# A change to a kernel

A Trainium2 kernel in raw Bass. Each change is traced through the code before it is run; then its result is given, and at the end why.

## The inputs

The reference program's inputs, by name, type and shape:

~~~text
L0_attn_base: bfloat16 [8, 512, 256]
L0_attn_Wq: bfloat16 [256, 256]
L0_attn_bq: bfloat16 [256]
L0_attn_Wk: bfloat16 [256, 256]
L0_attn_bk: bfloat16 [256]
L0_attn_Wv: bfloat16 [256, 256]
L0_attn_bv: bfloat16 [256]
L0_attn_Wo: bfloat16 [256, 256]
L0_attn_bo: bfloat16 [256]
L0_ffn_gate_w: float32 [8, 256]
L0_ffn_gate_b: float32 [8]
L0_ffn_w1: bfloat16 [8, 176, 256]
L0_ffn_w2: bfloat16 [8, 256, 176]
L0_ffn_w3: bfloat16 [8, 176, 256]
L0_ffn_sw1: bfloat16 [176, 256]
L0_ffn_sw2: bfloat16 [256, 176]
L0_ffn_sw3: bfloat16 [176, 256]
L1_attn_W_in: float32 [1280, 256]
L1_attn_W_dt: float32 [512, 128]
L1_attn_b_dt: float32 [512]
L1_attn_conv_w: float32 [512, 1, 4]
L1_attn_conv_b: float32 [512]
L1_attn_A_log: float32 [512, 16]
L1_attn_D_param: float32 [512]
L1_attn_W_out: float32 [256, 512]
L1_ffn_W_fc: float32 [1024, 256]
L1_ffn_W_proj: float32 [256, 1024]
~~~

## The kernel

This version passes the check below. Parts that the changes do not touch are left out, as marked.

~~~python
from contextlib import ExitStack
import concourse.bass as bass
from concourse import mybir
F32 = mybir.dt.float32
BF16 = mybir.dt.bfloat16
ALU = mybir.AluOpType
ACT = mybir.ActivationFunctionType
AX = mybir.AxisListType
P = 128
NBATCH = 8
T = 512
NT = T // P
D = 256
KD = D // P
HEADS = 2
ATTN_SCALE = 0.08837890625
NEXP = 8
INTER = 176
ROUTED = NEXP * INTER
HID = ROUTED + INTER
MCH = (HID + P - 1) // P
RCH = ROUTED // P
LASTM = HID - (MCH - 1) * P
DIN = 512
CT = DIN // P
NST = 16
NXB = 4
TAPS = 4
FF = 1024
FM = FF // P
GROUP = 64
PER = 64
FPER = 2 * PER
BPER = 3 * PER
WPER = 4 * PER
WSTEP = WPER // (MCH + RCH)
LN_EPS = 1e-5
F32_EPS = 1.1920929e-07
ZC, XC, BC, CC, DC = 0, 512, 1024, 1088, 1600
WCOLS = 1728
class Seq:
    def __init__(self, n, reg=None, unit=PER):
        self.n, self.reg, self.par, self.unit = n, reg, n % 2, unit
    def count(self, per, c):
        if self.reg is None:
            return self.n * per + c
        return (self.reg if per == self.unit else self.reg * (per // self.unit)) + (self.n * per + c)
def is_seq(s, n):
    return s.reg is None and s.n == n
def wait(eng, sem, value):
    if not (isinstance(value, int) and value <= 0):
        eng.wait_ge(sem, value)
def counted(eng, value):
    return value if isinstance(value, int) else eng.to_reg(value)
def rounds_norm(site, add=None):
    r = [[("V", (site, "stats"))], [("V", (site, "aggr"))], [("V", (site, "eps"))],
         [("G", (site, "rstd"))], [("V", (site, "apply"))]]
    if add:
        r.append([(add, (site, "add"))])
    return r
def rounds_norm_bf16(site, add=None):
    r = [[("V", (site, "stats"))], [("V", (site, "aggr"))], [("V", (site, "round"))], [("V", (site, "eps16"))],
         [("G", (site, "root"))], [("V", (site, "center"))], [("V", (site, "inverse"))], [("V", (site, "divide"))]]
    if add:
        r.append([(add, (site, "add"))])
    return r
def pipelined(stages, items):
    placed = [(st[2] if len(st) > 2 else d, st[0], st[1]) for d, st in enumerate(stages)]
    depth = max(d for d, _, _ in placed)
    return [[(e, (name, i - d)) for d, e, name in reversed(placed) if 0 <= i - d < items]
            for i in range(items + depth)]
def front_rounds():
# ... lines 73 to 81 left out
    r += [[(e, (name, i + 2)) for e, (name, i) in rnd] for rnd in later]
    r += [[("P", ("pv", 1))], [("A", ("pv_out", 1))], [("P", "wo")], [("A", "wo_out")], [("V", "wo_bias")],
          [("V", "wo_relu")]]
    r += rounds_norm_bf16("a", "V") + rounds_norm_bf16("y")
    r += [[("P", "y_turn")], [("A", "y_turned")], [("P", "gate")], [("A", "gate_abs")], [("A", "gate_exp")],
          [("A", "gate_log"), ("V", "gate_round")], [("V", "gate_rest")], [("V", "gate_log1p")],
          [("V", "gate_sum")], [("G", "gate_root")], [("V", "gate_bias")], [("V", "gate_gt")], [("V", "gate_eq")],
          [("V", "gate_low")], [("V", "gate_or")], [("V", "gate_rank")], [("V", "gate_pick")], [("V", "cw_hi")],
          [("V", "cw_rest")], [("V", "cw_mid")], [("V", "cw_lo")], [("P", "cw_turn")], [("A", "cw_turned")]]
    moe = pipelined([("P", "up", 0), ("A", "tanh", 1), ("P", "weigh", 1), ("V", "gated", 2)], MCH)
    r += [[(e, st) for e, st in rnd if not (st[0] == "weigh" and st[1] >= RCH)] for rnd in moe]
    r += [[("P", ("down", t))] for t in range(NT)] + rounds_norm("m", "V") + rounds_norm("h")
    r += [[("P", "h_turn")], [("A", "h_turned")], [("P", "dt"), ("P", "bm")], [("A", "dt_out"), ("V", "b_hi")],
          [("V", "b_rest")], [("V", "b_mid")], [("V", "b_lo")], [("P", "b_turn")], [("A", "b_turned")]]
    r += pipelined([("P", "c"), ("A", "c_out"), ("S", "c_store")], CT)
    r += pipelined([("P", "x"), ("A", "x_out"), ("V", "conv"), ("A", "x_tanh"), ("V", "u")], CT)
    r += pipelined([("P", "d"), ("A", "d_abs"), ("A", "d_exp"), ("A", "d_log"), ("V", "d_round"), ("G", "d_fix"),
                    ("G", "d_sum"), ("G", "delta"), ("G", "du")], CT)
    return r
def back_rounds():
    r = pipelined([("P", "z"), ("A", "z_tanh"), ("V", "z_silu"), ("G", "gated_y")], CT)
    r += [[("P", ("wout", t))] for t in range(NT)] + rounds_norm("w", "G") + rounds_norm("f")
    r += [[("P", "f_turn")], [("A", "f_turned")]]
    r += pipelined([("P", "fc"), ("A", "relu"), ("A", "square"), ("G", "fourth"), ("P", "ms")], FM)
    r += [[("P", ("proj", t))] for t in range(NT)] + [[("V", "rms_eps")], [("G", "rms")], [("V", ("o", "stats"))], [("V", ("o", "aggr"))],
          [("V", "o_r2")], [("V", "o_var")], [("V", ("o", "eps"))], [("G", ("o", "rstd"))], [("V", "o_scale")],
          [("V", ("o", "apply"))], [("G", ("o", "add"))], [("S", "store")]]
    return r
def quant_rounds():
    r = []
    for w in range(2):
        r += [[(e, (n, w))] for e, n in (("S", "load"), ("V", "cast"), ("V", "abs"), ("V", "sum"), ("V", "mean"),
                                         ("V", "clip"), ("V", "above"), ("V", "below"), ("V", "plus"), ("V", "minus"),
                                         ("V", "sign"), ("V", "scale"), ("P", "turn"), ("A", "turned"))]
    return r
FRONT, BACK, QUANT = front_rounds(), back_rounds(), quant_rounds()
COST = {
    "x_turn": 8, "x_turned": 13, "qk": 12, "v": 12, "qk_out": 13, "v_out": 12, "scores": 7, "raw": 13, "exp": 14,
    "turn": 8, "turned": 13, "pv": 12, "pv_out": 8, "wo": 12, "wo_out": 12, "y_turn": 8, "y_turned": 13, "gate": 15,
    "gate_abs": 6, "gate_exp": 5, "gate_log": 5, "gate_root": 58, "cw_turn": 6, "cw_turned": 5, "up": 12, "tanh": 8, "weigh": 7,
    "down": 14, "h_turn": 8, "h_turned": 13, "dt": 15, "dt_out": 7, "bm": 28, "b_turn": 9, "b_turned": 12, "c": 15,
    "c_out": 8, "c_store": 20, "x": 16, "x_out": 8, "x_tanh": 8, "d": 12, "d_abs": 12, "d_exp": 8, "d_log": 8,
    "d_fix": 15, "d_sum": 15, "delta": 15, "du": 15, "rstd": 10, "root": 10,
    "z": 15, "z_tanh": 8, "gated_y": 15, "wout": 17, "add": 26, "f_turn": 20, "f_turned": 13, "fc": 21, "relu": 8,
    "square": 8, "fourth": 15, "ms": 12, "proj": 35, "rms": 10, "store": 5, "load": 60,
}
OWN = 3
def cost(rnd):
    def of(step):
        name = step if isinstance(step, str) else step[1] if isinstance(step[1], str) else step[0]
        return COST.get(name, OWN)
    return max([OWN] + [sum(of(step) for e, step in rnd if e == engine) for engine in "PAGS"])
def places(rounds):
    at = {}
    for r in rounds:
        for e, step in r:
            at.setdefault(e, {})[step] = len(at.get(e, {})) + 1
    return at
FRONT_AT, BACK_AT, QUANT_AT = places(FRONT), places(BACK), places(QUANT)
assert all(len(at) <= FPER for at in FRONT_AT.values()) and all(len(at) <= PER for at in BACK_AT.values())
def sandwich(nc, base, wqT, bq, wkT, b_k, wvT, bv, woT, bo, gateT, gate_b, w1T, w3T, w2T, winT, wdtT, b_dt,
             conv_w, conv_b, a_log, d_param, woutT, w_fc, w_proj, ident, tri, sel_e, sel_n, out):
    c_rows = nc.dram_tensor("c_rows", [2, CT, P, T], F32).ap()
    ctx = ExitStack()
    with ctx:
        def sb(name, shape, dt=F32):
            return ctx.enter_context(nc.sbuf_tensor(name, shape, dt))
        def sem(name):
            return ctx.enter_context(nc.semaphore(name))
# ... lines 151 to 165 left out
        idf = sb("idf", [P, P])
# ... lines 167 to 170 left out
        b2 = sb("b2", [P, CT])
# ... lines 172 to 176 left out
        half = sb("half", [P, NT * NEXP])
# ... lines 178 to 181 left out
        xT = sb("xT", [P, KD, T], BF16)
        x1 = sb("x1", [P, NT, D], BF16)
        x2 = sb("x2", [P, 2, NT, D], BF16)
        hT = sb("hT", [P, 2, KD, T], BF16)
        b_rows = sb("b_rows", [P, 2, 2, T], BF16)
        u, delta, du = (sb(n, [P, CT + 1, T]) for n in ("u", "delta", "du"))
        NCB, NDA, NDB, NS, NP = 2, 4, 2, 3, 3
        c_all = sb("c_all", [P, NCB, 4, T])
        decay = sb("decay", [P, NDA, T])
        drive = sb("drive", [P, NDB, T])
        state = sb("state", [P, NS, T])
        prod = sb("prod", [P, NP, T])
        yd = sb("yd", [P, CT, T])
        arena = sb("arena", [P, 8704])
        def view(at, shape, dt=F32):
            n = 1
            for s in shape:
                n *= s
            words = n if dt == F32 else n // 2
            v = arena[:, at:at + words]
            if dt != F32:
                v = v.bitcast(dt)
            if len(shape) == 1:
                return v
            names = "abcd"[:len(shape)]
            return v.rearrange(f"p ({' '.join(names)}) -> p {' '.join(names)}", **dict(zip(names[1:], shape[1:])))
# ... lines 208 to 220 left out
        dtl = view(0, [T])
        bp = view(512, [NT, 2, 2, 64], BF16)
        br = view(1024, [NT, 64])
        cs = view(1280, [2, T])
        xc = view(2304, [2, T])
        xt = view(7424, [2, T])
        d_rl = view(3328, [2, T])
        d_t = view(4352, [2, T])
        d_l = view(5376, [2, T])
        d_q = view(6400, [2, T])
        tn = view(0, [NT, D])
        x3 = view(1024, [NT, D])
        x3T = view(2048, [KD, T])
        rl = view(3072, [T])
        h4 = view(3584, [2, T])
        hf = view(4608, [FM, T])
# ... lines 237 to 256 left out
        g_ab, g_rl, g_t, g_l, g_q, g_c, g_s, g_sp, g_sc, g_bi, g_rk, cw = (
            sb(f"g{i}", [P, NT, NEXP]) for i in range(12))
# ... lines 259 to 263 left out
        ps_b = ctx.enter_context(nc.psum_tensor("ps_b", [P, 2, T], F32))
        ps_y = ctx.enter_context(nc.psum_tensor("ps_y", [P, T], F32))
        ps_x = ctx.enter_context(nc.psum_tensor("ps_x", [P, 5, T], F32))
        def xb(i):
            return ps_x[:, i, :].bitcast(BF16)
        front = {e: sem(f"front_{n}_done") for e, n in zip("PAVG", ("pe", "act", "dve", "pool"))}
# ... lines 270 to 272 left out
        out_stored = sem("out_stored")
        b_spread = sem("b_spread")
        driven = sem("driven")
        decayed = sem("decayed")
        scanned = sem("scanned")
        multiplied = sem("multiplied")
        reduced = sem("reduced")
        y_taken = sem("y_taken")
        c_spread = [sem(f"c_spread{i}") for i in range(4)]
        weighted = sem("weighted")
        tapped = sem("tapped")
        w_first = sem("w_first")
        w_moe = sem("w_moe")
# ... lines 286 to 293 left out
        FIRST_N, MOE_N, SSM_N = 14, 4, 5
        def fr(s, e, step):
            return s.count(FPER, FRONT_AT[e][step])
        def bk(s, e, step):
            return s.count(BPER, BACK_AT[e][step])
        def slot(s, ct):
            return ct if ct < CT - 1 else CT - 1 + s.par
        def last_inc(at, e, step, ins, sems, per):
            n = len(at[e])
            ins.then_inc(sems[e], per - n + 1 if at[e][step] == n else 1)
        def f_done(e, step, ins):
            last_inc(FRONT_AT, e, step, ins, front, FPER)
        def b_done(e, step, ins):
            last_inc(BACK_AT, e, step, ins, back, BPER)
        def norm_stats(eng, site, src):
            for t in range(NT):
                ins = nc.vector.bn_stats(st6[site][:, t, :], src(t))
            return ins
        def norm_aggr(site):
            for t in range(NT):
                ins = nc.vector.bn_aggr(mv[site][:, t, :], st6[site][:, t, :])
            return ins
        def norm_eps(site):
            return nc.vector.tensor_scalar(ve[site][:], mv[site][:, :, 1], LN_EPS, None, ALU.add)
        def norm_rstd(site):
            return nc.gpsimd.tensor_tensor(rs[site][:], ve[site][:], mhalf[:], ALU.pow)
        def norm_apply(site, dst, src, scale=None):
            scale = rs[site] if scale is None else scale
            for t in range(NT):
                ins = nc.vector.tensor_scalar(dst(t), src(t), mv[site][:, t, 0:1], scale[:, t:t + 1],
                                              ALU.subtract, ALU.mult)
            return ins
        def turn_bf16(dst_bank, src):
            for k in range(KD):
                for t in range(NT):
                    ins = nc.tensor.transpose(xb(dst_bank)[:, k * T + t * P:k * T + (t + 1) * P],
                                              src[:, t, k * P:(k + 1) * P], idb[:])
            return ins
        def project(dst, lo, n, rhs):
            i = 0
            for part in range(3):
                for k in range(KD):
                    ins = nc.tensor.matmul(dst, win[:, k, part, lo:lo + n], rhs[:, k, :],
                                           start=(i == 0), stop=(i == 5))
                    i += 1
            return ins
# ... lines 340 to 477 left out
        def back_pe(eng, s, step):
# ... lines 479 to 485 left out
            elif name == "wout":
                eng.wait_ge(back["G"], bk(s, "G", ("gated_y", CT - 1)))
                t = i
                o = ps_x[:, t // 2, (t % 2) * D:(t % 2 + 1) * D]
# ... lines 490 to 513 left out
                o = ps_x[:, 2 + t // 2, (t % 2) * D:(t % 2 + 1) * D]
                for m in range(FM):
                    ins = nc.tensor.matmul(o, hf[:, m, t * P:(t + 1) * P], pjT[:, m, :],
                                           start=(m == 0), stop=(m == FM - 1))
            b_done("P", step, ins)
        def scan_pe(eng, s, j, part):
            n = j + 1
            if part == 0 and 0 <= n < PER:
                if n == 0:
                    eng.wait_ge(front["A"], fr(s, "A", "b_turned"))
                wait(eng, driven, s.count(PER, n - 1))
                ct, st = n // NST, n % NST
                lo = 64 * (ct % 2)
                nc.tensor.matmul(ps_b[:, n % 2, :], sel_b[lo:lo + 48, st, :], b_rows[lo:lo + 48, s.par, ct // 2, :],
                                 start=True, stop=True).then_inc(b_spread, 1)
            n = j - 3
            if part == 1 and 0 <= n < PER:
                if n % NST == 0:
                    wait(eng, y_taken, s.count(PER, n))
                eng.wait_ge(multiplied, s.count(PER, n + 1))
                nc.tensor.matmul(ps_y[:], idf[:], prod[:, n % NP, :], start=(n % NST == 0),
                                 stop=(n % NST == NST - 1)).then_inc(reduced, 1)
        def front_act(eng, s, step):
            name = step[0] if isinstance(step, tuple) else step
            i = step[1] if isinstance(step, tuple) else 0
            act = nc.scalar.activation
            if name == "x_turned":
                eng.wait_ge(front["P"], fr(s, "P", "x_turn"))
                ins = nc.scalar.copy(xT[:], xb(0))
            elif name == "qk_out":
                if i == 0:
                    wait(eng, back["G"], s.count(BPER, -BPER) if s.reg is not None or s.n >= 2 else 0)
                    wait(eng, out_stored, s.count(PER, -PER) if s.reg is not None or s.n >= 2 else 0)
                eng.wait_ge(front["P"], fr(s, "P", ("qk", i)))
                nc.scalar.copy(qT[:, i, :], ps_x[:, 1 + 2 * i, :])
# ... lines 549 to 597 left out
            elif name == "h_turned":
                eng.wait_ge(front["P"], fr(s, "P", "h_turn"))
                wait(eng, back["P"], s.count(BPER, BACK_AT["P"][("z", CT - 1)] - 2 * BPER))
                ins = nc.scalar.copy(hT[:, s.par], xb(2))
            elif name == "dt_out":
                eng.wait_ge(front["P"], fr(s, "P", "dt"))
                ins = nc.scalar.copy(dtl, ps_x[:, 3, :])
            elif name == "b_turned":
                eng.wait_ge(front["P"], fr(s, "P", "b_turn"))
                wait(eng, b_spread, s.count(PER, -PER))
                ins = nc.scalar.copy(b_rows[:, s.par], xb(0))
            elif name == "c_out":
                eng.wait_ge(front["P"], fr(s, "P", ("c", i)))
                wait(eng, c_stored[i % 2], s.count(PER, 32 * (i // 2)))
                ins = nc.scalar.copy(cs[:, i % 2, :], ps_x[:, 1 + i % 2, :])
            elif name == "x_out":
# ... lines 614 to 621 left out
            elif name == "x_tanh":
                eng.wait_ge(front["V"], fr(s, "V", ("conv", i)))
                if i >= 2:
                    eng.wait_ge(front["V"], fr(s, "V", ("u", i - 2)))
                ins = act(xt[:, i % 2, :], xc[:, i % 2, :], ACT.Tanh, scale=0.5)
            elif name == "d_abs":
                eng.wait_ge(front["P"], fr(s, "P", ("d", i)))
                if i >= 2:
                    eng.wait_ge(front["G"], fr(s, "G", ("delta", i - 2)))
                    eng.wait_ge(front["A"], fr(s, "A", ("d_exp", i - 2)))
                act(d_q[:, i % 2, :], ps_x[:, i % 2, :], ACT.Abs, bias=b2[:, i:i + 1])
                ins = act(d_rl[:, i % 2, :], ps_x[:, i % 2, :], ACT.Relu, bias=b2[:, i:i + 1])
            elif name == "d_exp":
                eng.wait_ge(front["A"], fr(s, "A", ("d_abs", i)))
                ins = act(d_t[:, i % 2, :], d_q[:, i % 2, :], ACT.Exp, scale=-1.0)
            elif name == "d_log":
                eng.wait_ge(front["A"], fr(s, "A", ("d_exp", i)))
                ins = act(d_l[:, i % 2, :], d_t[:, i % 2, :], ACT.Ln, bias=1.0)
            f_done("A", step, ins)
        def free_slot(eng, s, ct):
            back_by = 1 if ct < CT - 1 else 2
            wait(eng, y_taken, s.count(PER, NST * (ct + 1) - back_by * PER))
        def back_act(eng, s, step):
            name = step[0] if isinstance(step, tuple) else step
# ... lines 646 to 663 left out
            b_done("A", step, ins)
        def scan_act(eng, s, j, part):
            n = j + 1
            if part == 0 and 0 <= n < PER:
                ct, st = n // NST, n % NST
                if st == 0:
                    eng.wait_ge(front["G"], fr(s, "G", ("delta", ct)))
                if n == 0 and is_seq(s, 0):
                    eng.wait_ge(ready_in, 1)
                wait(eng, scanned, s.count(PER, n - NDA + 1))
                nc.scalar.activation(decay[:, n % NDA, :], delta[:, slot(s, ct), :], ACT.Exp,
                                     scale=a_neg[:, ct, st:st + 1]).then_inc(decayed, 1)
        def front_dve(eng, s, step):
# ... lines 677 to 747 left out
            elif name == "max":
                eng.wait_ge(front["V"], fr(s, "V", ("scale", i)))
                ins = nc.vector.tensor_reduce(mx[:, i, :], ee[:, i % 2], AX.X, ALU.max)
            elif name == "shift":
# ... lines 752 to 764 left out
            elif name == "gate_round":
                eng.wait_ge(front["A"], fr(s, "A", "gate_exp"))
                ins = ts(g_q[:], g_t[:], 1.0, -1.0, ALU.add, ALU.add)
            elif name == "gate_rest":
                eng.wait_ge(front["V"], fr(s, "V", "gate_round"))
                ins = tt(g_c[:], g_t[:], g_q[:], ALU.subtract)
            elif name == "gate_log1p":
                eng.wait_ge(front["V"], fr(s, "V", "gate_rest"))
                eng.wait_ge(front["A"], fr(s, "A", "gate_log"))
                ins = tt(g_s[:], g_c[:], g_l[:], ALU.add)
            elif name == "gate_sum":
                eng.wait_ge(front["V"], fr(s, "V", "gate_log1p"))
                ins = tt(g_sp[:], g_s[:], g_rl[:], ALU.add)
            elif name == "gate_bias":
                eng.wait_ge(front["G"], fr(s, "G", "gate_root"))
                ins = tt(g_bi[:], g_sc[:], gb[:].rearrange("p (o e) -> p o e", o=1).broadcast_to([P, NT, NEXP]), ALU.add)
            elif name in ("gate_gt", "gate_eq"):
                eng.wait_ge(front["V"], fr(s, "V", "gate_bias"))
                sj = g_bi[:].rearrange("p t (o j) -> p t o j", o=1).broadcast_to([P, NT, NEXP, NEXP])
                si = g_bi[:].rearrange("p t (i o) -> p t i o", o=1).broadcast_to([P, NT, NEXP, NEXP])
                dst, op = (g_gt, ALU.is_gt) if name == "gate_gt" else (g_eq, ALU.is_equal)
                ins = tt(dst, sj, si, op)
            elif name == "gate_low":
                eng.wait_ge(front["V"], fr(s, "V", "gate_eq"))
                ins = tt(g_eq, g_eq, triu[:].rearrange("p (o i) j -> p o i j", o=1).broadcast_to([P, NT, NEXP, NEXP]),
                         ALU.mult)
# ... lines 791 to 811 left out
            elif name == "gated":
                eng.wait_ge(front["A"], fr(s, "A", ("tanh", i)))
                eng.wait_ge(front["P"], fr(s, "P", ("weigh", i) if i < RCH else ("up", i)))
                m = LASTM if i == MCH - 1 else P
# ... lines 816 to 841 left out
            elif name == "conv":
                eng.wait_ge(front["A"], fr(s, "A", ("x_out", i)))
                for back_by in range(1, TAPS):
                    dst = xc[:, i % 2, back_by:T]
                    ins = stt(dst, ps_x[:, 3 + i % 2, 0:T - back_by], cw4[:, i, TAPS - 1 - back_by:TAPS - back_by],
                              dst, ALU.mult, ALU.add)
                    if back_by < TAPS - 1:
                        k = (TAPS - 2) * i + back_by
                        ins.then_inc(tapped, 1 if k < CT * (TAPS - 2) else PER - k + 1)
                        eng.wait_ge(tapped, s.count(PER, k))
            elif name == "u":
                eng.wait_ge(front["A"], fr(s, "A", ("x_tanh", i)))
                free_slot(eng, s, i)
                ins = stt(u[:, slot(s, i), :], xt[:, i % 2, :], 1.0, xc[:, i % 2, :], ALU.add, ALU.mult)
            elif name == "d_round":
                eng.wait_ge(front["A"], fr(s, "A", ("d_exp", i)))
                ins = ts(d_q[:, i % 2, :], d_t[:, i % 2, :], 1.0, -1.0, ALU.add, ALU.add)
            f_done("V", step, ins)
        def b_psum():
            return ps_x[:, 4, 0:NT * 64].rearrange("p (t a b n) -> p t a b n", t=NT, a=2, b=2)
        def b_part(part):
            return bp[:, :, :, :, part * NST:(part + 1) * NST]
        def back_dve(eng, s, step):
# ... lines 865 to 910 left out
        def scan_dve(eng, s, j, part):
            if part == 0 and 0 <= j < PER:
                ct = j // NST
                if j % NST == 0:
                    eng.wait_ge(front["G"], fr(s, "G", ("du", ct)))
                eng.wait_ge(b_spread, s.count(PER, j + 1))
                wait(eng, scanned, s.count(PER, j + 1 - NDB))
                nc.vector.tensor_tensor(drive[:, j % NDB, :], du[:, slot(s, ct), :], ps_b[:, j % 2, :],
                                        ALU.mult).then_inc(driven, 1)
            n = j - 1
            if part == 1 and 0 <= n < PER:
                eng.wait_ge(decayed, s.count(PER, n + 1))
                eng.wait_ge(driven, s.count(PER, n + 1))
                wait(eng, multiplied, s.count(PER, n + 1 - NS))
                nc.vector.tensor_tensor_scan(state[:, n % NS, :], decay[:, n % NDA, :], drive[:, n % NDB, :], 0.0,
                                             ALU.mult, ALU.add).then_inc(scanned, 1)
            n = j - 2
            if part == 2 and 0 <= n < PER:
                quad = n // 4
                if n % 4 == 0:
                    eng.wait_ge(c_spread[quad % 4], s.count(PER, 16 * (quad // 4 + 1)))
                eng.wait_ge(scanned, s.count(PER, n + 1))
                wait(eng, reduced, s.count(PER, n + 1 - NP))
                nc.vector.tensor_tensor(prod[:, n % NP, :], state[:, n % NS, :], c_all[:, quad % NCB, n % 4, :],
                                        ALU.mult).then_inc(multiplied, 1)
            n = j - 3
            if part == 2 and 0 <= n < PER and n % NST == NST - 1:
                ct = n // NST
                eng.wait_ge(reduced, s.count(PER, n + 1))
                if ct == 0 and (s.reg is not None or s.n > 0):
                    eng.wait_ge(back["P"], s.count(BPER, BACK_AT["P"][("wout", NT - 1)] - BPER))
                nc.vector.scalar_tensor_tensor(yd[:, ct, :], u[:, slot(s, ct), :], dpar[:, ct:ct + 1], ps_y[:],
                                               ALU.mult, ALU.add).then_inc(y_taken, NST)
        def front_pool(eng, s, step):
            name = step[0] if isinstance(step, tuple) else step
            i = step[1] if isinstance(step, tuple) else 0
            tt = nc.gpsimd.tensor_tensor
            if i == "rstd":
                eng.wait_ge(front["V"], fr(s, "V", (name, "eps")))
                ins = norm_rstd(name)
            elif i == "root":
                eng.wait_ge(front["V"], fr(s, "V", (name, "eps16")))
                ins = tt(sd[name][:], vb[name][:], hf4[:], ALU.pow)
            elif name == "gate_root":
                eng.wait_ge(front["V"], fr(s, "V", "gate_sum"))
                ins = tt(g_sc[:].rearrange("p t e -> p (t e)"), g_sp[:].rearrange("p t e -> p (t e)"), half[:], ALU.pow)
            elif name == "d_fix":
                eng.wait_ge(front["V"], fr(s, "V", ("d_round", i)))
                ins = tt(d_q[:, i % 2, :], d_t[:, i % 2, :], d_q[:, i % 2, :], ALU.subtract)
            elif name == "d_sum":
                eng.wait_ge(front["G"], fr(s, "G", ("d_fix", i)))
                eng.wait_ge(front["A"], fr(s, "A", ("d_log", i)))
                ins = tt(d_l[:, i % 2, :], d_l[:, i % 2, :], d_q[:, i % 2, :], ALU.add)
            elif name == "delta":
                eng.wait_ge(front["G"], fr(s, "G", ("d_sum", i)))
                free_slot(eng, s, i)
                ins = tt(delta[:, slot(s, i), :], d_l[:, i % 2, :], d_rl[:, i % 2, :], ALU.add)
            elif name == "du":
                eng.wait_ge(front["G"], fr(s, "G", ("delta", i)))
                eng.wait_ge(front["V"], fr(s, "V", ("u", i)))
                ins = tt(du[:, slot(s, i), :], delta[:, slot(s, i), :], u[:, slot(s, i), :], ALU.mult)
            f_done("G", step, ins)
        def back_pool(eng, s, step):
            name = step[0] if isinstance(step, tuple) else step
            i = step[1] if isinstance(step, tuple) else 0
# ... lines 976 to 979 left out
            elif name == "gated_y":
                eng.wait_ge(back["V"], bk(s, "V", ("z_silu", i)))
                eng.wait_ge(y_taken, s.count(PER, NST * (i + 1)))
                ins = tt(yd[:, i, :], yd[:, i, :], zs[:, i, :], ALU.mult)
            elif name == "w":
# ... lines 985 to 1003 left out
        def seq_rows(ap, s):
            i = s.n if s.reg is None else s.reg + s.n
            return ap[bass.ds(i, 1)].rearrange("o (t p) d -> p (o t) d", p=P)
        def load_x(eng, s):
            wait(eng, front["V"], s.count(FPER, FRONT_AT["V"][("a", "add")] - FPER))
            eng.dma_start(x_in[:], seq_rows(base, s)).then_inc(x_loaded, PER)
        def front_sync(eng, s, step):
            i = step[1]
            eng.wait_ge(front["A"], fr(s, "A", ("c_out", i)))
            if i == 0:
                wait(eng, multiplied, s.count(PER, -PER))
            eng.dma_start(c_rows[s.par, i], cs[:, i % 2, :]).then_inc(c_stored[i % 2], 32)
        def back_sync(eng, s, step):
            eng.wait_ge(back["G"], bk(s, "G", ("o", "add")))
            eng.dma_start(seq_rows(out, s), x3).then_inc(out_stored, PER)
        def scan_sync(eng, s, j, part):
            quads = [] if part > 0 else [0, 1] if j == -1 else ([j // 4 + 1] if j > 0 and j % 4 == 0 and j // 4 + 1 < NST else [])
            for q in quads:
                stored = counted(eng, s.count(PER, PER)) if q == 0 else None
                used = counted(eng, s.count(PER, 4 * (q - NCB + 1)))
                if q == 0:
                    for k in range(2):
                        eng.wait_ge(c_stored[k], stored)
                wait(eng, multiplied, used)
                rows = c_rows[s.par, q // 4].rearrange("(g k n o) t -> k g o n t", g=8, k=4, o=1)[q % 4]
                eng.dma_start(c_all[:, q % NCB], rows.broadcast_to([8, NST, 4, T])).then_inc(c_spread[q % 4], 16)
        def groups(v):
            return v.rearrange("p (g n) -> p g n", n=GROUP)
        def spread32(v):
            return v[:].rearrange("p (g o) -> p g o", o=1).broadcast_to([P, 32, GROUP])
        def quant_step(e, eng, step):
            name, w = step
            ts, tt = nc.vector.tensor_scalar, nc.vector.tensor_tensor
            def own(prev):
                eng.wait_ge(quant["V"], QUANT_AT["V"][(prev, w)])
# ... lines 1039 to 1086 left out
            elif name == "turn":
                eng.wait_ge(quant["V"], QUANT_AT["V"][("scale", w)])
                if w == 0:
                    eng.wait_ge(front["A"], FPER)
# ... lines 1091 to 1100 left out
                    ins = nc.scalar.copy(fcT[:].rearrange("p k f -> p (k f)"),
                                         ps_x[:, 0:2, :].rearrange("p a b -> p (a b)").bitcast(BF16))
                else:
                    for c in range(2):
                        ins = nc.scalar.copy(pjT[:, :, c * P:(c + 1) * P], xb(c).rearrange("p (m d) -> p m d", m=FM))
            ins.then_inc(quant[e], 1)
        STEPS = range(-1, PER + 3)
        def front_alone(e, eng, fn, s):
            for rnd in FRONT:
                for who, step in rnd:
                    if who == e:
                        fn(eng, s, step)
        def back_alone(e, eng, fn, s):
            for rnd in BACK:
                for who, step in rnd:
                    if who == e:
                        fn(eng, s, step)
        def iteration(e, eng, fns, s, first=False, last=False):
# ... lines 1119 to 1126 left out
            for k, at in enumerate(slots):
                if scan_fn is not None:
                    scan_fn(eng, s, STEPS[k // 3], k % 3)
                for kind, rnd in at:
                    for who, step in rnd:
# ... lines 1132 to 1137 left out
                        else:
                            front_fn(eng, after, step)
        def program(e, eng, fns):
            front_alone(e, eng, fns[1], Seq(0))
            iteration(e, eng, fns, Seq(0), first=True)
            with eng.Fori(0, PER * (NBATCH - 2), 2 * PER) as reg:
                iteration(e, eng, fns, Seq(1, reg))
                iteration(e, eng, fns, Seq(2, reg))
            iteration(e, eng, fns, Seq(NBATCH - 1), last=True)
            back_alone(e, eng, fns[2], Seq(NBATCH - 1))
        block = ctx.enter_context(nc.Block())
        @block.sync
        def _(sp):
            sp.dma_start(x_in[:], seq_rows(base, Seq(0))).then_inc(x_loaded, PER)
            kp = lambda a: a.rearrange("(k p) n -> p k n", p=P)
            col = lambda a: a.rearrange("(t p) -> p t", p=P)
            with nc.allow_non_contiguous_dma("small columns"):
                for dst, src in ((idf[:], ident), (wq[:], kp(wqT)), (wk[:], kp(wkT)), (wv[:], kp(wvT)), (wo[:], kp(woT)),
                                 (bqk[:, 0, :], col(bq)), (bqk[:, 1, :], col(b_k)),
                                 (bvo[:, 0, :], bv.rearrange("(o d) -> o d", o=1).broadcast_to([P, D])),
                                 (bvo[:, 1, :], bo.rearrange("(o d) -> o d", o=1).broadcast_to([P, D])),
                                 (wg_f[:], kp(gateT)), (gb[:], gate_b.rearrange("(o d) -> o d", o=1).broadcast_to([P, NEXP])),
                                 (triu[:].rearrange("p a b -> p (a b)"), tri.broadcast_to([P, NEXP * NEXP])),
                                 (sel_cw[:], sel_e), (sel_b[:].rearrange("p a b -> p (a b)"), sel_n)):
                    sp.dma_start(dst, src).then_inc(w_first, 16)
                sp.dma_start(win_f, kp(winT)).then_inc(w_in, 16)
                sp.dma_start(a_in[:], a_log.rearrange("(t p) n -> p t n", p=P)).then_inc(w_in, 16)
                sp.dma_start(b2[:], col(b_dt)).then_inc(w_in, 16)
                for dst, src in ((w1[:], kp(w1T)), (w3[:], kp(w3T)),
                                 (w2[:, 0:MCH - 1, :], w2T[0:(MCH - 1) * P, :].rearrange("(m p) d -> p m d", p=P)),
                                 (w2[0:LASTM, MCH - 1, :], w2T[(MCH - 1) * P:, :])):
                    sp.dma_start(dst, src).then_inc(w_moe, 16)
                for dst, src in ((wdt[:], wdtT), (cw4[:], conv_w.rearrange("(t p) k -> p t k", p=P)), (cb[:], col(conv_b)),
                                 (dpar[:], col(d_param)), (wout[:], woutT.rearrange("(t p) d -> p t d", p=P))):
                    sp.dma_start(dst, src).then_inc(w_ssm, 16)
            front_alone("S", sp, front_sync, Seq(0))
            load_x(sp, Seq(1))
            iteration("S", sp, (scan_sync, front_sync, back_sync), Seq(0), first=True)
            with sp.Fori(0, NBATCH - 3, 2) as reg:
                for n in (1, 2):
                    load_x(sp, Seq(n + 1, reg, 1))
                    iteration("S", sp, (scan_sync, front_sync, back_sync), Seq(n, reg, 1))
            iteration("S", sp, (scan_sync, front_sync, back_sync), Seq(NBATCH - 1), last=True)
            back_alone("S", sp, back_sync, Seq(NBATCH - 1))
            sp.wait_ge(out_stored, PER * NBATCH)
        @block.tensor
        def _(pe):
            program("P", pe, (scan_pe, front_pe, back_pe))
        @block.scalar
        def _(act):
            nc.scalar.preload_act_table_set("exp_and_others")
            act.wait_ge(w_in, 48)
            nc.scalar.activation(a_in[:], a_in[:], ACT.Exp).then_inc(ready_a, 1)
            program("A", act, (scan_act, front_act, back_act))
        @block.gpsimd
        def _(pool):
            program("G", pool, (None, front_pool, back_pool))
        @block.vector
        def _(dve):
            linked = [0]
            def link(ins):
                linked[0] += 1
                ins.then_inc(prep_link, 1)
                dve.wait_ge(prep_link, linked[0])
            tt, copy = nc.vector.tensor_tensor, nc.vector.tensor_copy
            nc.vector.memset(half[:], 0.5)
            nc.vector.memset(mhalf[:], -0.5)
            nc.vector.memset(hf4[:], 0.5)
            nc.vector.memset(ones_f[:], 1.0)
            dve.wait_ge(w_first, 16 * FIRST_N)
            copy(idb[:], idf[:])
            copy(bqk_f[:], bqk[:])
            link(copy(wg[:, :, 0, :], wg_f[:]))
            link(tt(wg_r[:], wg_f[:], wg[:, :, 0, :], ALU.subtract))
            link(copy(wg[:, :, 1, :], wg_r[:]))
            tt(wg[:, :, 2, :], wg_r[:], wg[:, :, 1, :], ALU.subtract).then_inc(ready_first, 1)
            dve.wait_ge(w_ssm, 16 * SSM_N)
            nc.vector.tensor_scalar(dpar[:], dpar[:], 0.5, None, ALU.mult)
            nc.vector.tensor_scalar(wout[:].rearrange("p c d -> p (c d)"), wout[:].rearrange("p c d -> p (c d)"), 0.5, None,
                                    ALU.mult)
            dve.wait_ge(w_in, 48)
            dve.wait_ge(ready_a, 1)
            nc.vector.tensor_scalar(a_neg[:], a_in[:], -1.0, None, ALU.mult)
            link(nc.vector.tensor_scalar(b2[:], b2[:], 2.0, None, ALU.mult))
            parts = lambda k, part: ((win[:, k, part, 0:DIN], slice(0, DIN)), (win[:, k, part, BC:WCOLS], slice(576, 1280)),
                                     (win[:, k, part, XC:XC + DIN].rearrange("p (a r n) -> p a r n", a=NXB, n=NST)[:, :, 0],
                                      slice(512, 576)))
            def staged(buf, k, cols):
                v = buf[:, k, cols]
                return v.rearrange("p (a n) -> p a n", n=NST) if cols == slice(512, 576) else v
            for part in range(3):
                for k in range(KD):
                    if part < 2:
                        for dst, cols in parts(k, part):
                            last = copy(dst, staged(win_f if part == 0 else win_r, k, cols))
                    else:
                        for (dst, cols), (mid, _) in zip(parts(k, 2), parts(k, 1)):
                            last = tt(dst, staged(win_r, k, cols), mid, ALU.subtract)
                link(last)
                if part == 0:
                    for k in range(KD):
                        for hi, cols in parts(k, 0):
                            last = tt(staged(win_r, k, cols), staged(win_f, k, cols), hi, ALU.subtract)
                    link(last)
            for part in range(3):
                for k in range(KD):
                    v = win[:, k, part, XC:XC + DIN].rearrange("p (a r n) -> p a r n", a=NXB, n=NST)
                    for r in range(1, DIN // (NXB * NST)):
                        last = copy(v[:, :, r], v[:, :, 0])
            last.then_inc(ready_in, 1)
            program("V", dve, (scan_dve, front_dve, back_dve))
def kernel(**inputs):
# ... lines 1250 to 1278 left out
    args = [nc.dram_tensor(k, a.shape, mybir.dt.from_np(a.dtype), kind="ExternalInput").ap() for k, a in arrays.items()]
    args.append(nc.dram_tensor("out_0", (NBATCH, T, D), F32, kind="ExternalOutput").ap())
# ... lines 1281 to 1284 left out
~~~

## The check

Each version is built for the chip and then run in the instruction-level simulator with its race detector on. The run must end, and the outputs must be finite and agree with the reference within bounds. A version can fail by a data race, a semaphore race, a deadlock, NaN or inf, wrong values, a read of memory that it has not written, or a refusal by the build. The simulator fills memory that was never written with NaN and refuses most reads of bytes that still belong to an earlier tile. The race detector takes semaphore waits and drains, with what follows from them, as order. Queue order serves between TensorE's matmuls and transposes, except in the row-tile case below; on another engine it does not order a compute instruction's write after an earlier compute instruction's read, whatever the distance. It also counts as data races, when nothing orders them, two engines on one PSUM bank and 32-partition quadrant, reads included; two matmuls from different row tiles of one tiling mode into one bank and quadrant; and two Pool instructions in which different Q7 cores both read or both write the same 16 partitions, the cores being counted from each operand's start partition. A wait on an engine's compute instruction covers its earlier compute instructions. Most reads of SBUF or PSUM bytes last written under another tensor's name are refused, padding included.

## Change 1, to the kernel above

~~~diff
--- before.py
+++ after.py
@@ -25,6 +25,7 @@
 CT = DIN // P
 NST = 16
 NXB = 4
+PE_PART = 2
 TAPS = 4
 FF = 1024
 FM = FF // P
@@ -85,7 +86,7 @@
     r += rounds_norm_bf16("a", "V") + rounds_norm_bf16("y")
     r += [[("P", "y_turn")], [("A", "y_turned")], [("P", "gate")], [("A", "gate_abs")], [("A", "gate_exp")],
           [("A", "gate_log"), ("V", "gate_round")], [("V", "gate_rest")], [("V", "gate_log1p")],
-          [("V", "gate_sum")], [("G", "gate_root")], [("V", "gate_bias")], [("V", "gate_gt")], [("V", "gate_eq")],
+          [("V", "gate_sum")]] + [[("G", ("gate_root", t))] for t in range(NT)] + [[("V", "gate_bias")], [("V", "gate_gt")], [("V", "gate_eq")],
           [("V", "gate_low")], [("V", "gate_or")], [("V", "gate_rank")], [("V", "gate_pick")], [("V", "cw_hi")],
           [("V", "cw_rest")], [("V", "cw_mid")], [("V", "cw_lo")], [("P", "cw_turn")], [("A", "cw_turned")]]
     moe = pipelined([("P", "up", 0), ("A", "tanh", 1), ("P", "weigh", 1), ("V", "gated", 2)], MCH)
@@ -118,7 +119,7 @@
 COST = {
     "x_turn": 8, "x_turned": 13, "qk": 12, "v": 12, "qk_out": 13, "v_out": 12, "scores": 7, "raw": 13, "exp": 14,
     "turn": 8, "turned": 13, "pv": 12, "pv_out": 8, "wo": 12, "wo_out": 12, "y_turn": 8, "y_turned": 13, "gate": 15,
-    "gate_abs": 6, "gate_exp": 5, "gate_log": 5, "gate_root": 58, "cw_turn": 6, "cw_turned": 5, "up": 12, "tanh": 8, "weigh": 7,
+    "gate_abs": 6, "gate_exp": 5, "gate_log": 5, "gate_root": 15, "cw_turn": 6, "cw_turned": 5, "up": 12, "tanh": 8, "weigh": 7,
     "down": 14, "h_turn": 8, "h_turned": 13, "dt": 15, "dt_out": 7, "bm": 28, "b_turn": 9, "b_turned": 12, "c": 15,
     "c_out": 8, "c_store": 20, "x": 16, "x_out": 8, "x_tanh": 8, "d": 12, "d_abs": 12, "d_exp": 8, "d_log": 8,
     "d_fix": 15, "d_sum": 15, "delta": 15, "du": 15, "rstd": 10, "root": 10,
@@ -185,12 +186,13 @@
         hT = sb("hT", [P, 2, KD, T], BF16)
         b_rows = sb("b_rows", [P, 2, 2, T], BF16)
         u, delta, du = (sb(n, [P, CT + 1, T]) for n in ("u", "delta", "du"))
-        NCB, NDA, NDB, NS, NP = 2, 4, 2, 3, 3
+        NCB, NDA, NDB, NS, NP, NQS = 2, 4, 2, 3, 3, 2
         c_all = sb("c_all", [P, NCB, 4, T])
         decay = sb("decay", [P, NDA, T])
         drive = sb("drive", [P, NDB, T])
         state = sb("state", [P, NS, T])
         prod = sb("prod", [P, NP, T])
+        quad_sum = sb("quad_sum", [P, NQS, T])
         yd = sb("yd", [P, CT, T])
         arena = sb("arena", [P, 8704])
         def view(at, shape, dt=F32):
@@ -276,6 +278,7 @@
         decayed = sem("decayed")
         scanned = sem("scanned")
         multiplied = sem("multiplied")
+        summed = sem("summed")
         reduced = sem("reduced")
         y_taken = sem("y_taken")
         c_spread = [sem(f"c_spread{i}") for i in range(4)]
@@ -517,8 +520,8 @@
                                            start=(m == 0), stop=(m == FM - 1))
             b_done("P", step, ins)
         def scan_pe(eng, s, j, part):
-            n = j + 1
-            if part == 0 and 0 <= n < PER:
+            n = 0 if (j, part) == (-1, 0) else j + 2 if part == 1 else -1
+            if 0 <= n < PER:
                 if n == 0:
                     eng.wait_ge(front["A"], fr(s, "A", "b_turned"))
                 wait(eng, driven, s.count(PER, n - 1))
@@ -527,12 +530,12 @@
                 nc.tensor.matmul(ps_b[:, n % 2, :], sel_b[lo:lo + 48, st, :], b_rows[lo:lo + 48, s.par, ct // 2, :],
                                  start=True, stop=True).then_inc(b_spread, 1)
             n = j - 3
-            if part == 1 and 0 <= n < PER:
-                if n % NST == 0:
-                    wait(eng, y_taken, s.count(PER, n))
-                eng.wait_ge(multiplied, s.count(PER, n + 1))
-                nc.tensor.matmul(ps_y[:], idf[:], prod[:, n % NP, :], start=(n % NST == 0),
-                                 stop=(n % NST == NST - 1)).then_inc(reduced, 1)
+            if part == PE_PART and 0 <= n < PER and n % 4 == 3:
+                if n % NST == 3:
+                    wait(eng, y_taken, s.count(PER, n - 3))
+                eng.wait_ge(summed, s.count(PER, n + 1))
+                nc.tensor.matmul(ps_y[:], idf[:], quad_sum[:, n // 4 % NQS, :], start=(n % NST == 3),
+                                 stop=(n % NST == NST - 1)).then_inc(reduced, 4)
         def front_act(eng, s, step):
             name = step[0] if isinstance(step, tuple) else step
             i = step[1] if isinstance(step, tuple) else 0
@@ -776,7 +779,7 @@
                 eng.wait_ge(front["V"], fr(s, "V", "gate_log1p"))
                 ins = tt(g_sp[:], g_s[:], g_rl[:], ALU.add)
             elif name == "gate_bias":
-                eng.wait_ge(front["G"], fr(s, "G", "gate_root"))
+                eng.wait_ge(front["G"], fr(s, "G", ("gate_root", NT - 1)))
                 ins = tt(g_bi[:], g_sc[:], gb[:].rearrange("p (o e) -> p o e", o=1).broadcast_to([P, NT, NEXP]), ALU.add)
             elif name in ("gate_gt", "gate_eq"):
                 eng.wait_ge(front["V"], fr(s, "V", "gate_bias"))
@@ -930,17 +933,28 @@
                 if n % 4 == 0:
                     eng.wait_ge(c_spread[quad % 4], s.count(PER, 16 * (quad // 4 + 1)))
                 eng.wait_ge(scanned, s.count(PER, n + 1))
-                wait(eng, reduced, s.count(PER, n + 1 - NP))
+                wait(eng, summed, s.count(PER, n + 1 - NP))
                 nc.vector.tensor_tensor(prod[:, n % NP, :], state[:, n % NS, :], c_all[:, quad % NCB, n % 4, :],
                                         ALU.mult).then_inc(multiplied, 1)
-            n = j - 3
-            if part == 2 and 0 <= n < PER and n % NST == NST - 1:
+            n = j - 4
+            if part == 1 and 0 <= n < PER and n % NST == NST - 1:
                 ct = n // NST
                 eng.wait_ge(reduced, s.count(PER, n + 1))
                 if ct == 0 and (s.reg is not None or s.n > 0):
                     eng.wait_ge(back["P"], s.count(BPER, BACK_AT["P"][("wout", NT - 1)] - BPER))
                 nc.vector.scalar_tensor_tensor(yd[:, ct, :], u[:, slot(s, ct), :], dpar[:, ct:ct + 1], ps_y[:],
                                                ALU.mult, ALU.add).then_inc(y_taken, NST)
+        def scan_pool(eng, s, j, part):
+            n = j - 2
+            if part == 2 and 0 <= n < PER and n % 4 > 0:
+                if n % 4 == 1:
+                    wait(eng, reduced, s.count(PER, n + 3 - 4 * NQS))
+                else:
+                    eng.wait_ge(summed, s.count(PER, n))
+                eng.wait_ge(multiplied, s.count(PER, n + 1))
+                acc = quad_sum[:, n // 4 % NQS, :]
+                nc.gpsimd.tensor_tensor(acc, prod[:, (n - 1) % NP, :] if n % 4 == 1 else acc, prod[:, n % NP, :],
+                                        ALU.add).then_inc(summed, 2 if n % 4 == 1 else 1)
         def front_pool(eng, s, step):
             name = step[0] if isinstance(step, tuple) else step
             i = step[1] if isinstance(step, tuple) else 0
@@ -953,7 +967,7 @@
                 ins = tt(sd[name][:], vb[name][:], hf4[:], ALU.pow)
             elif name == "gate_root":
                 eng.wait_ge(front["V"], fr(s, "V", "gate_sum"))
-                ins = tt(g_sc[:].rearrange("p t e -> p (t e)"), g_sp[:].rearrange("p t e -> p (t e)"), half[:], ALU.pow)
+                ins = tt(g_sc[:, i, :], g_sp[:, i, :], half[:, 0:NEXP], ALU.pow)
             elif name == "d_fix":
                 eng.wait_ge(front["V"], fr(s, "V", ("d_round", i)))
                 ins = tt(d_q[:, i % 2, :], d_t[:, i % 2, :], d_q[:, i % 2, :], ALU.subtract)
@@ -1104,7 +1118,7 @@
                     for c in range(2):
                         ins = nc.scalar.copy(pjT[:, :, c * P:(c + 1) * P], xb(c).rearrange("p (m d) -> p m d", m=FM))
             ins.then_inc(quant[e], 1)
-        STEPS = range(-1, PER + 3)
+        STEPS = range(-1, PER + 4)
         def front_alone(e, eng, fn, s):
             for rnd in FRONT:
                 for who, step in rnd:
@@ -1191,7 +1205,7 @@
             program("A", act, (scan_act, front_act, back_act))
         @block.gpsimd
         def _(pool):
-            program("G", pool, (None, front_pool, back_pool))
+            program("G", pool, (scan_pool, front_pool, back_pool))
         @block.vector
         def _(dve):
             linked = [0]
~~~

### Trace

1. Hunks in order.
 - `PE_PART = 2`: a new constant.
 - `front_rounds`: `gate_root` becomes four Pool steps `("gate_root", t)`. `COST` for it goes from 58 to 15.
 - New SBUF tensor `quad_sum` [128, 2, 512] F32 (4096 bytes per partition) and new semaphore `summed`.
 - `scan_pe`: spread n moves to (j = n-2, part 1), with n = 0 at (-1, 0). The reduction becomes one matmul per four items at (n+3, 2), from `quad_sum`, with `reduced` += 4.
 - `gate_bias` waits for `("gate_root", NT - 1)`.
 - `scan_dve`: `prod` waits on `summed`, and the `yd` step moves to (n+4, 1).
 - `scan_pool` is new: adds on Pool, with `summed` += 2, 1, 1.
 - `gate_root` body: slice i of `g_sc`, `g_sp`, and `half[:, 0:NEXP]`.
 - `STEPS` ends at j = 67. `program("G", ...)` passes `scan_pool`.

2. Spread into `ps_b`. Does each n in 0..63 occur once? `n = 0 if (j, part) == (-1, 0) else j + 2 if part == 1 else -1`: j = -1, part 1 gives 1; j = 0 gives 2; j = 61 gives 63; j = 62 gives 64, excluded. Bank n%2 was last read by drive n-2, and `wait(eng, driven, s.count(PER, n - 1))` covers that read. For n = 0 in sequence 1 the wait is 63, which is drive 62, the last reader of bank 0. For n = 16 the operand rows move to partition 64, another row tile. Its earlier user of bank 0 is spread 14, and driven >= 15 implies drive 14, which waited b_spread >= 15. The two row tiles are ordered by semaphores.

3. Values of `summed`. Items 1, 2, 3 give 2, 3, 4; items 5, 6, 7 give 6, 7, 8; item 63 ends at 64. The per-sequence total is 16*4 = 64 = PER, so `s.count(PER, ...)` stays aligned. `reduced`: items 3, 7, ..., 63 give 4, 8, ..., 64, also 64.

4. Is a `prod` slot overwritten early? NP = 3. Prod 3 writes slot 0 and waits summed >= 1, reached only at 2, when item 1's add has read both prod 0 and prod 1. Prod 4 (slot 1) waits for 2: prod 1 read. Prod 5 (slot 2) waits for 3: prod 2 read. Prod 6 (slot 0) waits for 4: prod 3 read. Sequence 1, prod 0 writes slot 0; sequence 0 last put prod 63 in slot 0, and prod 0's wait is 64 + 0 + 1 - 3 = 62. That does not cover the read of prod 63.

5. Following that up: sequence 0's slots are n%3, and 63%3 = 0, 62%3 = 2, 61%3 = 1. Sequence 1 restarts at slot 0, although 64%3 = 1. Prod 0 of sequence 1 overwrites slot 0, which holds prod 63, after summed >= 62 only (item 61). Pool's add for item 63 reads slot 0 and raises summed to 64. Does another wait order it? Prod 0 is at (2, 2) of iteration 1, and the DVE `yd` step for n = 63 is at (67, 1) of iteration 0: `eng.wait_ge(reduced, s.count(PER, n + 1))`, i.e. reduced >= 64, and DVE executes it before iteration 1. That matmul waited summed >= 64, so the add is complete. The wait sits earlier on DVE's own queue, so it closes the question for slots 0, 1 and 2 alike.

6. Other buffers restarting across sequences. `state` (NS = 3): scan 0 of sequence 1 at (1, 1) follows the same DVE wait, which implies every multiply is done. `decay` has 4 slots and 64 is a multiple; `drive` has 2, `ps_b` 2, `quad_sum` 2 with 16 quads. These continue evenly.

7. `quad_sum` reuse. Item 4q+1 waits reduced >= 4q-4. q = 0: -4, skipped; q = 1: 0, skipped, slot 1 fresh; q = 2: 4, the matmul of quad 0. Sequence 1, q = 0: 60, the matmul of quad 14, slot 0. That matmul had waited for quad 14's last add, so Pool's own earlier reads of the slot are ordered too. Items 2 and 3 wait `summed, s.count(PER, n)`, i.e. 2 and 3: the preceding in-place add has completed. The first add writes the whole slot from `prod` operands, so no unwritten byte is read.

8. Can different increments meet a `summed` wait? Item 4q+1 on Pool does not wait on item 4q-1. Both increments come from one engine, whose queue the Trainium skill's PSUM page gives as strict FIFO, and a wait on an engine's compute instruction covers its earlier compute instructions under the check. All operands start at partition 0, so each Q7 core keeps its own partitions. All are SBUF, legal for Pool.

9. `ps_y`. `start=(n % NST == 3)` occurs at 3, 19, 35, 51; stop at 15, 31, 47, 63. The start at 19 waits y_taken >= 16, given by the `yd` step of ct 0 after its read. The `yd` step waits reduced >= 16, so PE is finished in that bank. No accumulation step is lost: four groups of four items make the sixteen. The addition order changes but remains fp32.

10. Deadlock, by global slot order. Prod n at (n+2, 2) needs scan n at (n+1, 1) and an add no later than (n, 2). Add n at (n+2, 2) needs prod n in the same slot, and that prod does not need this add. Reduction n at (n+3, 2) needs (n+2, 2). The `yd` step at (n+4, 1) follows. Start at n = 19 is at (22, 2), after (19, 1). Last: reduction 63 at j = 66, `yd` at j = 67, inside `range(-1, PER + 4)`. The scan alone has no cycle.

11. Now Pool can block the scan. Which Pool front and back waits depend on the scan? `gated_y` needs y_taken of its own sequence, finished in the previous iteration. `delta` of ct 0..2 needs y_taken of the running scan: ct 2 at (51, 1), slot 157 of 207. DVE's `u` has the same wait and lies in an earlier round pipeline, so it is the tighter one. Before the change that `yd` step was slot 155 of 204 (0.760); now 157/207 is 0.758. The `wout` wait of ct 0 moves from 59/204 to 61/207, slightly later, which helps. The distribution code in `iteration` is left out. After `u` 2 the d rounds cost about 341, largely Pool, against a whole of roughly two thousand by the printed costs, so `u` 2 should come after the limit. The gate change adds 2 to an earlier cost.

12. Gate. Four steps write disjoint slices of `g_sc`; t = 0..3 cover all 32 columns. `half` is filled by DVE's memset, covered by the `gate_sum` wait. `gate_bias` waits for the last, covering the others. The count per sequence grows by 3; `last_inc` pads to FPER from `len(at[e])`. `cost` takes `step[0]` since `step[1]` is an int. A left-out use of the old key cannot be seen.

13. `u`, `delta`, `du` reuse: y_taken implies reduced, summed, multiplied, scanned, hence decayed and driven; the chain survives the removal of the direct prod matmul. `c_all` is still guarded by `multiplied`.

14. Space: 4096 bytes more per partition; the total cannot be formed, since weight declarations are left out. One semaphore more.

15. Weighing: no fault found. The riskiest access is prod 0 of a new sequence overwriting prod 63's slot, closed by the `reduced` wait in the `yd` step at j = 67. What remains are the unseen slot placement and SBUF total. The forecast is that the version passes.

Verdict before the run: it passes the check (chance of passing: 84 in 100).

### Result

The version deadlocked.

~~~text
DeadlockException: Deadlock detected!
simulate(): machine quiescent with 9 timeline(s) still parked — deadlock:
  Core 0: ACT waits for PL, PL waits for DVE, DVE waits for ACT.
  The program has branches, so an instruction said to be still to come may never run.
  Core 0: ACT is stuck at I-4241 (EventSemaphore, just before kernel.py:635): front_pool_done (Sem103) is 140 and must be >= 141. PL I-6054 (TensorTensor, kernel.py:981) would add 1, but comes 5 instructions after I-6047, where PL is stuck; 62 more instructions would add to it.
  Core 0: PL is stuck at I-6047 (EventSemaphore, just before kernel.py:956): multiplied (Sem116) is 57 and must be >= 58. DVE I-8724 (TensorTensor, kernel.py:937) would add 1, but comes 4 instructions after I-8718, where DVE is stuck; 198 more instructions would add to it.
  Core 0: DVE is stuck at I-8718 (EventSemaphore, just before kernel.py:928): decayed (Sem114) is 58 and must be >= 59. ACT I-4245 (Activation, kernel.py:677) would add 1, but comes 3 instructions after I-4241, where ACT is stuck; 197 more instructions would add to it.
  Core 0: PE is stuck at I-1381 (Matmult, kernel.py:530): driven (Sem113) is 60 and must be >= 61. DVE I-8727 (TensorTensor, kernel.py:921) would add 1, but comes 6 instructions after I-8718, where DVE is stuck; 195 more instructions would add to it.
  Core 0: SP is stuck at I-161 (DMACopy, kernel.py:1043): multiplied (Sem116) is 57 and must be >= 60. DVE I-8724 (TensorTensor, kernel.py:937) would add 1, but comes 4 i
~~~

## Trying a fix

In sequence 0's scan, ACT at `d_abs` wants `front_pool_done` 141 = 128 + 13. The wait is on `("delta", i - 2)` with i = 2, and Pool's next increment is the `delta` add. Pool is in `scan_pool`, wanting `multiplied` 58; DVE wants `decayed` 59, which ACT issues only after `d_abs`. PE follows; SP's line is cut. In the `d` pipeline `d_abs` 2 sits in round 3, `delta` 0 in round 7. This forward wait was harmless while Pool had no scan; `program("G", pool, (scan_pool, front_pool, back_pool))` set it off. `d_abs` i must come no earlier than `delta` i-2. Staggering the items in pairs supplies that; deeper buffers would need space that cannot be totalled. No other printed wait on Pool points to a later round.

~~~diff
--- before.py
+++ after.py
@@ -97,6 +97,9 @@
     r += pipelined([("P", "c"), ("A", "c_out"), ("S", "c_store")], CT)
     r += pipelined([("P", "x"), ("A", "x_out"), ("V", "conv"), ("A", "x_tanh"), ("V", "u")], CT)
-    r += pipelined([("P", "d"), ("A", "d_abs"), ("A", "d_exp"), ("A", "d_log"), ("V", "d_round"), ("G", "d_fix"),
-                    ("G", "d_sum"), ("G", "delta"), ("G", "du")], CT)
+    pair = pipelined([("P", "d"), ("A", "d_abs"), ("A", "d_exp"), ("A", "d_log"), ("V", "d_round"), ("G", "d_fix"),
+                      ("G", "d_sum"), ("G", "delta"), ("G", "du")], 2)
+    more = [[(e, (name, i + 2)) for e, (name, i) in rnd] for rnd in pair]
+    gap = 7
+    r += pair[:gap] + [a + b for a, b in zip(pair[gap:], more)] + more[len(pair) - gap:]
     return r
 def back_rounds():
~~~

`d_abs` 2 and 3 move to rounds 8 and 9, after `delta` 0 and 1 in rounds 7 and 8, so ACT no longer waits on a later Pool round. Step counts and each engine's last step stay. The printed costs of these rounds sum to 337 against 341, so `u` 2 should barely move against its `y_taken` wait. The risks are the left-out slot placement and a forward wait in left-out lines that this deadlock hid; both seem moderate. Chance of passing: 82 in 100.

The patched version passed the check.

The pass confirms that the forward wait behind this deadlock is gone; the patched version was not run on a chip. The patch cures the fault. It gives up overlap between the first and second pair of `d` items. "`d_abs` i must come no earlier than `delta` i-2" asks too much: only i of 2 and 3 wait, and the scan's buffers tolerate a lead of some slots. Deeper `d` buffers were another place.

## Why change 1 failed

Each queue stops at an unmet wait, so a wait on a later round is safe only while the awaited engine can run ahead; the code and the message give this rule. `(None, front_pool, back_pool)` left Pool free of scan work, and that protected `d_abs`. A chip would hang too: the Trainium skill's page on debugging hangs names unsatisfiable semaphore waits as a cause.

The trace in hindsight. The trace's forecast was wrong. Step 11 went wrong. It asked "Which Pool front and back waits depend on the scan?" and did not ask which engines wait on Pool's front steps, so the printed wait in `d_abs` was not visited.

The step had already summed the d rounds to 341, which recounts correctly. Of that, rounds 3 to 6 cost 28 + 28 + 16 + 30 = 102. Against its own estimate of about two thousand over 207 slots, that is roughly ten slots. The cycle needs about nine: `decay` n+1 is at (n, 0) and the add n at (n+2, 2). The danger was therefore visible before the run, though the exact placement was not.

Step 10's "The scan alone has no cycle" holds for the scan by itself; step 15's "no fault found" stretched it to the interleaved program. The patched version leaves the scan as the change made it and passes with only the `d` rounds rearranged.

To carry over. When an engine that ran free gains steps of an interleaved stream, list every wait by other engines on its older steps. Check whether the waiting step is placed earlier than the awaited one by more slots than the new stream tolerates.
